# A change to a kernel

A Trainium2 kernel in raw Bass for eight cores. Each change is traced through the code before it is run; then its result is given, and at the end why.

## The inputs

From the reference program:

~~~python
kernel_name = 'mk_seq_postln_d1_jaxref_1024_0634b2'
def setup_inputs(seed: int = 0):
    np.random.seed(seed)
    _w = jnp.asarray
    def _L0_attn_setup():
        import jax, jax.numpy as jnp
        import numpy as np
        B, S, E, H, D = (2, 2048, 1024, 16, 64)
        key = jax.random.key(seed)
        ks = jax.random.split(key, 9)
        sc = 0.02
        return {'x': jax.random.normal(ks[0], (B, S, E), dtype=jnp.float32), 'Wq': jax.random.normal(ks[1], (H, E, D), dtype=jnp.float32) * sc, 'bq': jax.random.normal(ks[2], (H, D), dtype=jnp.float32) * sc, 'Wk': jax.random.normal(ks[3], (H, E, D), dtype=jnp.float32) * sc, 'bk': jax.random.normal(ks[4], (H, D), dtype=jnp.float32) * sc, 'Wv': jax.random.normal(ks[5], (H, E, D), dtype=jnp.float32) * sc, 'bv': jax.random.normal(ks[6], (H, D), dtype=jnp.float32) * sc, 'Wo': jax.random.normal(ks[7], (E, E), dtype=jnp.float32) * sc, 'bo': jax.random.normal(ks[8], (E,), dtype=jnp.float32) * sc}
    _L0_attn_in = _L0_attn_setup()
    def _L0_ffn_setup():
        import jax, jax.numpy as jnp
        import numpy as np
        DIM = 1024
        HIDDEN = 3072
        SCALE = 1.0 / 127.0
        def _dequant(w_int, dtype):
            return w_int.astype(dtype) * jnp.asarray(SCALE, dtype)
        key = jax.random.key(seed)
        k_x, k_g, k_u, k_d = jax.random.split(key, 4)
        x = jax.random.normal(k_x, (4, 2048, DIM), dtype=jnp.float32)
        w_gate = jax.random.randint(k_g, (HIDDEN, DIM), -127, 128, dtype=jnp.int32)
        w_up = jax.random.randint(k_u, (HIDDEN, DIM), -127, 128, dtype=jnp.int32)
        w_down = jax.random.randint(k_d, (DIM, HIDDEN), -127, 128, dtype=jnp.int32)
        return {'x': x, 'w_gate': w_gate, 'w_up': w_up, 'w_down': w_down}
    _L0_ffn_in = _L0_ffn_setup()
    _d = {
        "L0_attn_x": _L0_attn_in["x"],
        "L0_attn_Wq": _L0_attn_in["Wq"],
        "L0_attn_bq": _L0_attn_in["bq"],
        "L0_attn_Wk": _L0_attn_in["Wk"],
        "L0_attn_bk": _L0_attn_in["bk"],
        "L0_attn_Wv": _L0_attn_in["Wv"],
        "L0_attn_bv": _L0_attn_in["bv"],
        "L0_attn_Wo": _L0_attn_in["Wo"],
        "L0_attn_bo": _L0_attn_in["bo"],
        "L0_ffn_w_gate": _L0_ffn_in["w_gate"],
        "L0_ffn_w_up": _L0_ffn_in["w_up"],
        "L0_ffn_w_down": _L0_ffn_in["w_down"],
    }
    _x0 = _d["L0_attn_x"]
    _d["L0_attn_x"] = jax.random.normal(jax.random.fold_in(jax.random.key(seed), 1), (4, 4096, 1024), dtype=_x0.dtype)
    del _x0
    return _d
~~~

## The kernel

This version passes the check below. Parts that the changes do not touch are left out, as marked.

~~~python
import numpy as np
import ml_dtypes
from contextlib import ExitStack
import concourse.bass as bass
import concourse.mybir as mybir
from concourse.bass_utils import run_bass_kernel_spmd
F32 = mybir.dt.float32
BF16 = mybir.dt.bfloat16
I32 = mybir.dt.int32
AF = mybir.ActivationFunctionType
ALU = mybir.AluOpType
SEQ, EMB, NHEAD, DHEAD, HID = 4096, 1024, 16, 64, 3072
NPAIR, NEC, NHC = 8, 8, 24
NQ = 2048
NTC = SEQ // 128
# ... lines 16 to 23 stand in the diff
class Plan:
    def __init__(self):
        self.tiles = []
        self.blocks = []
# ... lines 28 to 38 stand in the diff
                c = 8 * t
                own = [[(kc, 0, 512)] for kc in range(c + 1)]
                own += [[(c + 1, 0, 448), (c + 7, 448, 64)], [(c + 2, 0, 384), (c + 6, 384, 128)],
                        [(c + 3, 0, 320), (c + 5, 320, 192)], [(c + 4, 0, 256)]]
                first = len(self.tiles)
                for i, pieces in enumerate(own):
                    if i >= c:
                        self.masked[len(self.tiles)] = len(self.masked)
# ... lines 47 to 171 stand in the diff
            for qt in range(8 * half, 8 * half + 8):
                self._unit('Y', qt, 0)
                if qt % 8:
                    self.dve.append(('N', 16 + qt - 1))
                self._unit('Y', qt, 1)
                self.act.append(('R', 16 + qt))
            self.dve.append(('N', 16 + qt))
    def _new(self, *unit):
        self.unit_no[unit] = len(self.units)
        self.units.append(unit)
# ... lines 182 to 188 stand in the diff
def build():
    nc = bass.Bass("TRN2", target_bir_lowering=False)
    es = ExitStack()
    d = {}
    for name, shape, dt in [
        ('x', (8, 128, NEC, 512), F32), ('xq', (NQ, EMB), F32),
# ... lines 195 to 205 stand in the diff
    es.enter_context(nc.sbuf_tensor('arena', [128, 207 * KB], mybir.dt.uint8))
    def place(name, kb, shape, dt):
        return nc.alloc_sbuf_tensor_at(name, list(shape), dt, offset=SBUF0 + int(kb * KB))
    o_allT = place('o_allT', 0, [128, NPAIR, NQ], BF16)
    x1T = place('x1T', 0, [128, NEC, NQ], BF16)
    xT = place('xT', 32, [128, NEC, SEQ], BF16)
    x1 = place('x1', 32, [128, 16, EMB], BF16)
# ... lines 213 to 241 stand in the diff
    st = place('st', 206.78125, [128, 2, 2, 6], F32)
    mv = place('mv', 206.875, [128, 2, 2], F32)
    ln_sb = place('ln_sb', 206.90625, [128, 2, 1], F32)
# ... lines 245 to 254 stand in the diff
    ntile = len(plan.tiles)
    def sem(name):
# ... lines 257 to 263 stand in the diff
    sem_wv = [sem(f'sem_wv{i}') for i in range(2)]
    sem_wo = sem('sem_wo')
    sem_wgu = [sem(f'sem_wgu{i}') for i in range(4)]
    sem_wd = sem('sem_wd')
    sem_xq = [sem(f'sem_xq{i}') for i in range(2)]
    sem_unit = sem('sem_unit')
    sem_ev = sem('sem_ev')
    sem_s = sem('sem_s')
# ... lines 272 to 279 stand in the diff
    sem_mv = sem('sem_mv')
    sem_ln = sem('sem_ln')
    sem_rs = sem('sem_rs')
    sem_n = sem('sem_n')
    sem_g = sem('sem_g')
    sem_u = sem('sem_u')
# ... lines 286 to 299 stand in the diff
                    sp.wait_ge(sem_unit, plan.done('V', 3, 15))
                else:
                    sp.wait_ge(sem_ev, plan.done('W', qt - 2, 1))
                sp.dma_start(xq_sb[:, qt % 2], d['xq'][qt * 128:(qt + 1) * 128]).then_inc(
                    sem_xq[qt % 2], 16)
            for j in range(16):
                sp.wait_ge(sem_n, 16 + j + 1)
                sp.dma_start(y[j * 128:(j + 1) * 128], y2[:, j % NY2]).then_inc(sem_y[j % NY2], 16)
            for i in range(NY2):
                sp.wait_ge(sem_y[i], 16 * (16 // NY2))
        @block.gpsimd
        def _(pool):
            def load_qk(p):
                if p >= 2:
                    pool.wait_ge(sem_unit, plan.done('K', p - 2, 7))
                    pool.wait_ge(sem_unit, plan.done('Q', p - 2, 3))
                pool.dma_start(wk_sb[:, p % 2], d['wk'][p]).then_inc(sem_wk[p % 2], 16)
                pool.dma_start(wq_sb[:, p % 2], d['wq'][p]).then_inc(sem_wq[p % 2], 16)
            def load_v(g):
                if g >= 2:
                    pool.wait_ge(sem_unit, plan.done('V', g - 2, 15))
                pool.dma_start(wv_sb[:, g % 2], d['wv'][g]).then_inc(sem_wv[g % 2], 16)
            def load_x(b):
                pool.dma_start(xT[:, :, b * 512:(b + 1) * 512], d['x'][b]).then_inc(sem_xin[b], 16)
            def add_bias(qt):
                pool.wait_ge(sem_xq[qt % 2], 16 * (qt // 2 + 1))
                pool.tensor_add(xq_sb[:, qt % 2], xq_sb[:, qt % 2], bo_sb[:]).then_inc(sem_xqb, 1)
            def load_gu(i):
                if i >= 4:
                    pool.wait_ge(sem_u, 2 * (i - 3))
# ... lines 330 to 340 stand in the diff
            for b in range(2, 8):
# ... lines 342 to 351 stand in the diff
            add_bias(1)
            pool.wait_ge(sem_unit, plan.done('K', 7, 7))
            pool.wait_ge(sem_unit, plan.done('Q', 7, 3))
            for i in range(4):
                load_gu(i)
            for qt in range(2, 16):
# ... lines 358 to 364 stand in the diff
                               d['wd'][:, 4 * c:4 * c + 4]).then_inc(sem_wd, 16)
                load_gu(8 + c)
            for i in range(14, 2 * NHC):
# ... lines 368 to 415 stand in the diff
                _, qt, half = unit
                if qt % 8 == 0 and half == 0:
                    pe.wait_ge(sem_h, 48 * (qt // 8 + 1))
                    pe.wait_ge(sem_wd, 16 * 6)
                for hc in range(NHC):
                    inst = pe.matmul(ps[:], hT[:, hslot(hc), (qt % 8) * 128:(qt % 8 + 1) * 128],
# ... lines 422 to 424 left out
            def scores(g):
                p, t, pieces, _, place = plan.tiles[g]
                if place == 0:
                    pe.wait_ge(sem_ev, plan.done('K', p, 2 * t + 1))
                    pe.wait_ge(sem_ev, plan.done('Q', p, t))
                if g >= 2:
                    pe.wait_ge(sem_exp, g - 1)
                for kc, c0, n in pieces:
                    for h in range(2):
                        r = slice(64 * h, 64 * h + 64)
                        inst = pe.matmul(ps_s[g % 2][:, h, c0:c0 + n],
                                         K2T[r, p % 2, kc * 128:(kc + 1) * 128],
# ... lines 437 to 480 stand in the diff
                q1 = (w // 48) * 1024 + half * 512
                if w < 2:
                    pe.wait_ge(sem_exp, ntile - 1 + w)
                if half == 0:
                    pe.wait_ge(sem_wgu[i % 4], 32 * (i // 4 + 1))
                if hc == 0:
                    pe.wait_ge(sem_ev, plan.done('T', q1 // 128 + 3))
                if w >= 2:
                    pe.wait_ge(sem_silu, w - 1)
                for ec in range(NEC):
                    inst = pe.matmul(bank[:, 0, :], wgb[:, i % 4, ec, :], x1T[:, ec, q1:q1 + 512],
                                     start=(ec == 0), stop=(ec == NEC - 1))
                inst.then_inc(sem_g, 1)
                if w >= 2:
                    pe.wait_ge(sem_h, w - 1)
                for ec in range(NEC):
# ... lines 497 to 537 stand in the diff
                    act.wait_ge(sem_mv, no + 1)
                    act.activation(ln_sb[:, no % 2], mv[:, no % 2, 1:2], AF.Ln,
                                   bias=eps_sb[:]).then_inc(sem_ln, 1)
                    act.wait_ge(sem_ln, no + 1)
# ... lines 542 to 550 left out
        def _(dve):
            def project(unit, ps):
                kind, a, i = unit
                if kind == 'K':
                    dve.tensor_scalar(K2T[:, a % 2, i * 512:(i + 1) * 512], ps[:],
                                      bk_sb[:, a:a + 1], None, ALU.add).then_inc(sem_ev, 1)
                elif kind == 'Q':
# ... lines 558 to 576 stand in the diff
                    dve.wait_ge(sem_bn, 2 * norm + 2)
                    dve.bn_aggr(mv[:, norm % 2, :], st[:, norm % 2]).then_inc(sem_mv, 1)
            def rows_out(unit, ps, no):
                _, qt, half = unit
                cols = slice(half * 512, (half + 1) * 512)
                if half == 0:
                    dve.wait_ge(sem_xqb, qt + 1)
                    if qt >= 2:
                        dve.wait_ge(sem_n, qt - 1)
                dve.tensor_add(y1[:, qt % 2, cols], ps[:], xq_sb[:, qt % 2, cols]).then_inc(sem_ev, 1)
                dve.wait_ge(sem_ev, no + 1)
                statistics(y1[:, qt % 2, cols], half, qt)
            def down(unit, ps, no):
                _, qt, half = unit
                cols = slice(half * 512, (half + 1) * 512)
                if half == 0 and qt >= NY2:
                    dve.wait_ge(sem_y[qt % NY2], 16 * (qt // NY2))
                dve.scalar_tensor_tensor(y2[:, qt % NY2, cols], ps[:], FS2, x1[:, qt, cols],
# ... lines 595 to 608 stand in the diff
                        dve.tensor_copy(x1T[:, :, qt * 128:(qt + 1) * 128],
                                        ps[:].bitcast(BF16).rearrange("p (e k) -> p e k", k=128)
                                        ).then_inc(sem_ev, 1)
                    elif unit[0] == 'Y':
# ... lines 613 to 615 left out
                elif what == 'M':
                    dve.wait_ge(sem_exp, no + 1)
                    for kc, c0, n in plan.tiles[no][2]:
                        part = PT[:, no % NSLOT, :, c0:c0 + 64]
                        inst = dve.tensor_mul(part, part,
# ... lines 621 to 633 stand in the diff
                        src, dst = y1[:, no % 2], x1[:, no]
                    else:
                        src = dst = y2[:, (no - 16) % NY2]
                    dve.tensor_scalar(dst, src, mv[:, no % 2, 0:1], rs[:, no % 2],
                                      ALU.subtract, ALU.mult).then_inc(sem_n, 1)
                else:
# ... lines 640 to 642 left out
                    if no == 48:
                        dve.wait_ge(sem_unit, plan.done('Y', 7, 1))
# ... lines 645 to 648 left out
def _prep_shared(inp):
    bf = ml_dtypes.bfloat16
# ... lines 651 to 654 left out
    bq = np.asarray(inp['L0_attn_bq'], np.float32)
    bk = np.asarray(inp['L0_attn_bk'], np.float32)
    bv = np.asarray(inp['L0_attn_bv'], np.float32)
    bo = np.asarray(inp['L0_attn_bo'], np.float32)
# ... lines 659 to 668 left out
    sh = {}
# ... lines 670 to 672 left out
    v1 = vfm.reshape(NEC, 128, EMB).transpose(1, 0, 2)
    sh['wv'] = np.ascontiguousarray(
        v1.reshape(128, NEC, 4, 256).transpose(2, 0, 1, 3))
    sh['wo'] = np.ascontiguousarray(Wo.reshape(NPAIR, 128, EMB).transpose(1, 0, 2))
# ... lines 677 to 693 stand in the diff
    return np.concatenate([np.arange(128 * c + 64 * r, 128 * c + 64 * r + 64) for c in range(NTC)])
def _key_order(r):
    own = np.arange(64 * r, 64 * r + 64)
    return np.concatenate([own, (own + 64) % 128])
def _mask(r):
    keys, rows = _key_order(r), np.arange(64 * r, 64 * r + 64)
    return np.ascontiguousarray((keys[:, None] <= rows[None, :]).astype(ml_dtypes.bfloat16))
def kernel(**inputs):
    inp = {k: np.asarray(v) for k, v in inputs.items()}
    x = np.asarray(inp['L0_attn_x'], np.float32)
    sh = _prep_shared(inp)
# ... lines 705 to 720 left out
~~~

## The check

Each version is built for the chip and then run in the instruction-level simulator with its race detector on. The run must end, and the outputs must be finite and agree with the reference within bounds. A version can fail by a data race, a semaphore race, a deadlock, NaN or inf, wrong values, a read of memory that it has not written, or a refusal by the build. The simulator fills memory that was never written with NaN and refuses most reads of bytes that still belong to an earlier tile. The race detector takes semaphore waits and drains, with what follows from them, as order. Queue order serves between TensorE's matmuls and transposes, except in the row-tile case below; on another engine it does not order a compute instruction's write after an earlier compute instruction's read, whatever the distance. It also counts as data races, when nothing orders them, two engines on one PSUM bank and 32-partition quadrant, reads included; two matmuls from different row tiles of one tiling mode into one bank and quadrant; and two Pool instructions in which different Q7 cores both read or both write the same 16 partitions, the cores being counted from each operand's start partition. A wait on an engine's compute instruction covers its earlier compute instructions. Most reads of SBUF or PSUM bytes last written under another tensor's name are refused, padding included.

## Change 1, to the kernel above

~~~diff
--- before.py
+++ after.py
@@ -16,8 +16,9 @@
 SCALE = 0.125
 FS2 = 1.0 / (127.0 * 127.0)
 EPS = 1e-5
-NSLOT = 8
+NSLOT = 7
 LAG = 3
+GAP = 1.5
 NY2 = 4
 SBUF0 = 16512
 KB = 1024
@@ -28,11 +29,10 @@
         self.block_tiles = []
         self.units = []
         self.unit_no = {}
+        self.row_units = []
         self.pe = []
         self.act = []
         self.dve = []
-        self.batches = []
-        self.batch_of = {}
         self.masked = {}
         for p in range(NPAIR):
             for t in range(4):
@@ -47,125 +47,112 @@
                     self.tiles.append((p, t, pieces, sum(x[2] for x in pieces), i))
                 self.blocks.append((p, t))
                 self.block_tiles.append(range(first, len(self.tiles)))
+        self._first_units()
         self._attention()
         self._network()
-    def _attention(self):
-        due = {}
-        for b, own in enumerate(self.block_tiles):
-            for i in range(0, len(own), 2):
-                group = list(own[i:i + 2])
-                n = len(self.batches)
-                self.batches.append((b, group))
-                self.batch_of.update(dict.fromkeys(group, n))
-                due.setdefault(min(group[-1] + LAG, len(self.tiles) - 1), []).append(n)
+    def _first_units(self):
         for i in range(8):
             self._unit('K', 0, i)
-            for g in range(2):
-                self._unit('V', g, 2 * i)
-                self._unit('V', g, 2 * i + 1)
+            self._unit('V', 0, 2 * i)
+            self._unit('V', 0, 2 * i + 1)
             if i % 2:
                 self._unit('Q', 0, i // 2)
-        steps, sums, held = [], [], None
-        norms = {}
-        for g, (p, t, _, _, place) in enumerate(self.tiles):
-            if t == 0 and place == 0:
-                steps = self._beside_pair(p)
-                in_pair = 0
-            self.pe.append(('S', g))
-            self.act.append(('X', g))
-            for qt in norms.get(g - 2, ()):
-                self.act.append(('R', qt))
-            for m in (g - 1, g) if g == len(self.tiles) - 1 else (g - 1,):
-                if m in self.masked:
-                    self.dve.append(('M', m))
-            for qt in norms.get(g - 3, ()):
-                self.dve.append(('N', qt))
-            for n in due.get(g, ()):
-                self.pe.append(('PV', n))
-                b, group = self.batches[n]
-                if group[-1] == self.block_tiles[b][-1]:
-                    self.dve.append(('D', b))
-                    sums.append((b, g))
-            in_pair += 1
-            if in_pair % 2 or in_pair == 68:
-                while True:
-                    waiting = sums and sums[0][1] < g
-                    between = not steps or steps[0][1][-1] == 0
-                    if waiting and between:
-                        self._unit('B', sums.pop(0)[0])
-                    elif not steps or (steps[0][0] > in_pair and not waiting):
-                        break
-                    if not steps or (between and steps[0][0] > in_pair):
-                        break
-                    _, (*unit, step) = steps.pop(0)
-                    if step == 0:
-                        held = self._new(*unit)
-                    self.pe.append(('U', held, step, step))
-                    if step == 7:
-                        self.dve.append(('E', held))
-                        if unit[0] == 'W' and unit[2] == 1:
-                            norms.setdefault(g, []).append(unit[1])
-        assert not steps
-        for g, some in norms.items():
-            last = len(self.tiles) - 1
-            if g + 2 > last:
-                self.act.extend(('R', qt) for qt in some)
-            if g + 3 > last:
-                self.dve.extend(('N', qt) for qt in some)
-        for b, _ in sums:
-            self._unit('B', b)
-    def _beside_pair(self, p):
-        def spread(units, first, last):
-            steps = [u + (i,) for u in units for i in range(8)]
-            return [(first + (last - first) * n // len(steps), s) for n, s in enumerate(steps)]
-        nxt = [('K', p + 1, i) for i in range(8)] + [('Q', p + 1, i) for i in range(4)]
-        g = p // 2 + 1
-        if p < 2:
-            return spread(nxt, 1, 66)
-        if p < 6 and p % 2 == 0:
-            return spread(nxt + [('V', g, i) for i in range(8)], 1, 66)
-        if p < 6:
-            return spread([('V', g, i) for i in range(8, 16)] + nxt, 1, 66)
-        if p == 6:
-            return spread(nxt[:4] + nxt[8:10], 1, 66)
-        def rows(qts, behind):
-            out = []
-            for qt in qts:
-                out += [('W', qt, 0), ('W', qt, 1)]
-                if qt >= behind:
-                    out.append(('T', qt - behind))
-            return out
-        pair = [('K', 7, i) for i in range(4, 8)] + [('Q', 7, i) for i in range(2, 4)]
-        return (spread(pair, 1, 14) + spread(rows(range(0, 4), 1), 14, 28) +
-                spread(rows(range(4, 8), 1), 28, 49) + spread(rows(range(8, 12), 1), 49, 67))
+            if 1 <= i <= 4:
+                self._unit('V', 1, i - 1)
+    def _attention(self):
+        slots = self._slots()
+        n = len(self.tiles)
+        steps = []
+        for k, (first, last) in enumerate(slots):
+            steps += [(first + (last - first) * e / 8, k, e) for e in range(8)]
+        norms, parts = {}, []
+        for g in range(n + LAG):
+            b4 = g - LAG
+            if b4 >= 0 and b4 < n - LAG:
+                self.pe.append(('PV', (b4, b4 % 2)))
+            if g < n:
+                self.pe.append(('S', g))
+                self.act.append(('X', g))
+                for qt in norms.pop(g - 2, ()):
+                    self.act.append(('R', qt))
+                    norms.setdefault(-g - 1, []).append(qt)
+                self._steps(steps, g + 0.5, norms, g)
+                if g - 1 in self.masked:
+                    self.dve.append(('M', g - 1))
+                if parts:
+                    self.dve.append(('B', parts.pop(0)))
+                for qt in norms.pop(-g, ()):
+                    self.dve.append(('N', qt))
+                if b4 >= 0:
+                    if b4 < n - LAG:
+                        self.pe.append(('PV', (b4, 1 - b4 % 2)))
+                    self._block_end(b4, parts)
+                self._steps(steps, g + 1, norms, g)
+        self.dve.append(('M', n - 1))
+        self._steps(steps, 2 * n, norms, n - 1)
+        for some in norms.values():
+            self.act.extend(('R', qt) for qt in some if ('R', qt) not in self.act)
+            self.dve.extend(('N', qt) for qt in some)
+        for qt in range(4):
+            self._unit('T', qt)
+        for g in range(n - LAG, n):
+            self.pe.append(('PV', (g, g % 2)))
+            self._unit('T', 4 + g - (n - LAG))
+            self.pe.append(('PV', (g, 1 - g % 2)))
+            self._block_end(g, parts)
+        self._unit('T', 7)
+    def _block_end(self, g, parts):
+        p, t, _, _, _ = self.tiles[g]
+        b = 4 * p + t
+        if g == self.block_tiles[b][-1]:
+            self.dve.append(('D', b))
+            parts.extend((b, i) for i in range(4))
+            if b == len(self.blocks) - 1:
+                self.dve.extend(('B', x) for x in parts)
+    def _steps(self, steps, now, norms, g):
+        while steps and steps[0][0] < now:
+            _, k, e = steps.pop(0)
+            self.pe.append(('R', (k, e)))
+            if e == 7 and k:
+                no = self.row_units[k - 1]
+                self.dve.append(('E', no))
+                if self.units[no][0] == 'W' and self.units[no][2] == 1:
+                    norms.setdefault(g, []).append(self.units[no][1])
+    def _slots(self):
+        def kq(p):
+            return [('K', p, 0), ('K', p, 1), ('Q', p, 0), ('K', p, 2), ('K', p, 3), ('Q', p, 1),
+                    ('K', p, 4), ('K', p, 5), ('Q', p, 2), ('K', p, 6), ('K', p, 7), ('Q', p, 3)]
+        def v(g, first, last):
+            return [('V', g, i) for i in range(first, last)]
+        beside = [(0, 68, kq(1) + v(1, 4, 10)), (68, 136, v(1, 10, 16) + kq(2)),
+                  (136, 204, kq(3) + v(2, 0, 6)), (204, 272, v(2, 6, 12) + kq(4)),
+                  (272, 340, v(2, 12, 16) + kq(5) + v(3, 0, 2)), (340, 408, v(3, 2, 8) + kq(6)),
+                  (408, 440, v(3, 8, 16)), (440, 476, kq(7)[:9]), (476, 490, kq(7)[9:]),
+                  (492, 540, [('W', qt, half) for qt in range(8) for half in range(2)])]
+        slots = []
+        for first, last, units in beside:
+            each = (last - first) / len(units)
+            for i, unit in enumerate(units):
+                self.row_units.append(self._new(*unit))
+                slots.append((first + each * i, first + each * (i + 1) - GAP))
+        slots.append((last, last + 1))
+        return slots
     def _network(self):
         def waves(*ws):
             for w in ws:
                 self.pe.append(('G', w))
                 self.act.append(('G', w))
                 self.dve.append(('H', w))
-        def project(*qts):
-            for qt in qts:
-                self._unit('W', qt, 0)
-                self._unit('W', qt, 1)
-        def stats(*norms):
-            self.act.extend(('R', n) for n in norms)
-            self.dve.extend(('N', n) for n in norms)
-        def transpose(*qts):
-            for qt in qts:
-                self._unit('T', qt)
         waves(0, 1, 2)
-        project(12)
-        transpose(11)
-        project(13)
-        stats(12, 13)
-        waves(3, 4)
-        transpose(12, 13)
-        project(14, 15)
-        stats(14, 15)
-        waves(5, 6)
-        transpose(14, 15)
-        waves(*range(7, 48))
+        for qt in range(8, 16):
+            self._unit('W', qt, 0)
+            self._unit('W', qt, 1)
+            self.act.append(('R', qt))
+            waves(2 * qt - 13)
+            self.dve.append(('N', qt))
+            waves(2 * qt - 12)
+            self._unit('T', qt)
+        waves(*range(19, 48))
         for half in range(2):
             if half:
                 waves(*range(48, 96))
@@ -182,7 +169,7 @@
         return self.unit_no[unit]
     def _unit(self, *unit):
         u = self._new(*unit)
-        self.pe.append(('U', u, 0, 7))
+        self.pe.append(('U', u))
         self.dve.append(('E', u))
     def done(self, *unit):
         return self.unit_no[unit] + 1
@@ -195,11 +182,10 @@
         ('wq', (NPAIR, 128, NEC, 128), F32), ('wk', (NPAIR, 128, NEC, 128), F32),
         ('wv', (4, 128, NEC, 256), F32), ('wo', (128, NPAIR, EMB), F32),
         ('bq', (128, NPAIR), F32), ('bk', (128, NPAIR), F32),
-        ('bo', (128, EMB), F32), ('bv', (128, EMB), F32),
+        ('bo', (128, EMB), F32), ('bv', (128, 4, 256), F32),
         ('wg', (NHC, 128, NEC, 128), I32), ('wu', (NHC, 128, NEC, 128), I32),
         ('wd', (128, NHC, EMB), I32),
         ('mk', (128, 64), BF16), ('ident', (128, 128), BF16),
-        ('ones_col', (128, 32), BF16), ('pick', (128, 128), BF16),
     ]:
         d[name] = nc.dram_tensor(name, list(shape), dt, kind="ExternalInput").ap()
     y = nc.dram_tensor('y', [NQ, EMB], F32, kind="ExternalOutput").ap()
@@ -213,29 +199,25 @@
     y2 = place('y2', 64, [128, NY2, EMB], F32)
     wgb = place('wgb', 80, [128, 4, NEC, 128], BF16)
     wub = place('wub', 88, [128, 4, NEC, 128], BF16)
-    V2 = place('V2', 96, [128, 2, NTC, 256], BF16)
+    V2 = place('V2', 96, [128, 2, NTC, 2, 3, 64], BF16)
     wo_sb = place('wo_sb', 96, [128, NPAIR, EMB], BF16)
     hT = place('hT', 96, [128, NHC, 1024], BF16)
-    K2T = place('K2T', 128, [128, 2, SEQ], BF16)
-    Q2T = place('Q2T', 144, [128, 2, NQ], BF16)
+    K2T = place('K2T', 144, [128, 2, SEQ], BF16)
+    y1 = place('y1', 144, [128, 2, EMB], F32)
     wd_sb = place('wd_sb', 144, [128, NHC, EMB], BF16)
-    wq_sb = place('wq_sb', 152, [128, 2, NEC, 128], BF16)
-    wk_sb = place('wk_sb', 156, [128, 2, NEC, 128], BF16)
-    wv_sb = place('wv_sb', 160, [128, 2, NEC, 256], BF16)
-    xq_sb = place('xq_sb', 160, [128, 2, EMB], F32)
-    PT = place('PT', 168, [128, NSLOT, 2, 512], BF16)
-    y1 = place('y1', 184, [128, 2, EMB], F32)
-    bv_sb = place('bv_sb', 192, [128, EMB], F32)
+    Q2T = place('Q2T', 160, [128, 2, NQ], BF16)
+    bo_sb = place('bo_sb', 160, [128, EMB], F32)
+    wq_sb = place('wq_sb', 168, [128, 2, NEC, 128], BF16)
+    wk_sb = place('wk_sb', 172, [128, 2, NEC, 128], BF16)
+    wv_sb = place('wv_sb', 176, [128, 2, NEC, 256], BF16)
+    xq_sb = place('xq_sb', 176, [128, 2, EMB], F32)
+    PT = place('PT', 184, [128, NSLOT, 2, 512], BF16)
     gs = place('gs', 192, [128, 2, 512], BF16)
-    bo_sb = place('bo_sb', 196, [128, EMB], F32)
-    o_sb = place('o_sb', 200, [128, 512], F32)
+    o_sb = place('o_sb', 198, [128, 2, 512], F32)
     rb_sb = place('rb_sb', 202, [128, 512], F32)
-    den_sb = place('den_sb', 204, [128, 512], BF16)
-    zeros = place('zeros', 205, [128, 512], BF16)
-    pick_sb = place('pick_sb', 206, [128, 128], BF16)
-    ident = place('ident_sb', 206.25, [128, 128], BF16)
-    mask_sb = place('mask_sb', 206.5, [128, 64], BF16)
-    onescol = place('onescol', 206.625, [128, 32], BF16)
+    bv_sb = place('bv_sb', 204, [128, 2, 256], F32)
+    ident = place('ident_sb', 206, [128, 128], BF16)
+    mask_sb = place('mask_sb', 206.25, [128, 64], BF16)
     bq_sb = place('bq_sb', 206.6875, [128, NPAIR], F32)
     bk_sb = place('bk_sb', 206.71875, [128, NPAIR], F32)
     eps_sb = place('eps_sb', 206.75, [128, 1], F32)
@@ -245,10 +227,9 @@
     rs = place('rs', 206.9375, [128, 2, 1], F32)
     ps_s = [es.enter_context(nc.psum_tensor(f'ps_s{i}', [128, 2, 512], F32)) for i in range(2)]
     ps_u = [es.enter_context(nc.psum_tensor(f'ps_u{i}', [128, 512], F32)) for i in range(2)]
-    ps_o = es.enter_context(nc.psum_tensor('ps_o', [128, 512], F32))
-    ps_den = es.enter_context(nc.psum_tensor('ps_den', [128, 512], F32))
-    def own(ec, qt):
-        return xT[:, ec, qt * 1024:(qt + 1) * 1024].rearrange("p (c k) -> p c k", k=128)[:, :, 0:64]
+    ps_o = es.enter_context(nc.psum_tensor('ps_o', [128, 2, 512], F32))
+    def own(ec, qt, part):
+        return xT[part, ec, qt * 1024:(qt + 1) * 1024].rearrange("p (c k) -> p c k", k=128)[:, :, 0:64]
     def hslot(hc):
         return (hc + 8) % NHC
     plan = Plan()
@@ -257,7 +238,8 @@
         return es.enter_context(nc.semaphore(name))
     sem_const = sem('sem_const')
     sem_bo = sem('sem_bo')
-    sem_zero = sem('sem_zero')
+    sem_bv = sem('sem_bv')
+    sem_set = sem('sem_set')
     sem_xin = [sem(f'sem_xin{i}') for i in range(8)]
     sem_wk = [sem(f'sem_wk{i}') for i in range(2)]
     sem_wq = [sem(f'sem_wq{i}') for i in range(2)]
@@ -272,8 +254,9 @@
     sem_exp = sem('sem_exp')
     sem_mask = sem('sem_mask')
     sem_pv = sem('sem_pv')
-    sem_den = sem('sem_den')
     sem_o = sem('sem_o')
+    sem_sum = sem('sem_sum')
+    sem_rb = sem('sem_rb')
     sem_on = sem('sem_on')
     sem_xqb = sem('sem_xqb')
     sem_bn = sem('sem_bn')
@@ -286,14 +269,18 @@
     sem_silu = sem('sem_silu')
     sem_h = sem('sem_h')
     sem_y = [sem(f'sem_y{i}') for i in range(NY2)]
-    consts = [('bq', bq_sb), ('bk', bk_sb), ('bv', bv_sb), ('mk', mask_sb), ('pick', pick_sb),
-              ('ones_col', onescol), ('ident', ident)]
+    consts = [('bq', bq_sb), ('bk', bk_sb), ('mk', mask_sb),
+              ('ident', ident)]
     with nc.Block() as block:
         @block.sync
         def _(sp):
             for name, dst in consts:
                 sp.dma_start(dst[:], d[name]).then_inc(sem_const, 16)
-            sp.wait_ge(sem_xin[7], 16)
+            sp.dma_start(bv_sb[:], d['bv'][:, 0:2]).then_inc(sem_const, 16)
+            for g in range(2, 4):
+                sp.wait_ge(sem_ev, plan.done('V', g - 2, 15))
+                sp.dma_start(bv_sb[:, g % 2], d['bv'][:, g]).then_inc(sem_bv, 16)
+            sp.wait_ge(sem_s, plan.block_tiles[4 * 6 + 3][-1] + 1)
             sp.dma_start(bo_sb[:], d['bo']).then_inc(sem_bo, 16)
             for qt in range(16):
                 if qt < 2:
@@ -330,11 +317,11 @@
                 hc = i % NHC
                 pool.dma_start(wgb[:, i % 4], d['wg'][hc]).then_inc(sem_wgu[i % 4], 16)
                 pool.dma_start(wub[:, i % 4], d['wu'][hc]).then_inc(sem_wgu[i % 4], 16)
-            pool.memset(zeros[:], 0.0).then_inc(sem_zero, 1)
-            pool.memset(eps_sb[:], EPS).then_inc(sem_zero, 1)
             pool.dma_start(wk_sb[:, 0], d['wk'][0]).then_inc(sem_wk[0], 16)
             load_x(0)
             load_v(0)
+            pool.memset(V2[:, :, :, :, 1, :], 1.0).then_inc(sem_set, 1)
+            pool.memset(eps_sb[:], EPS).then_inc(sem_set, 1)
             load_x(1)
             load_v(1)
             pool.dma_start(wq_sb[:, 0], d['wq'][0]).then_inc(sem_wq[0], 16)
@@ -342,10 +329,12 @@
                 load_x(b)
             load_qk(1)
             load_v(2)
+            load_qk(2)
+            load_qk(3)
             load_v(3)
-            for p in range(2, NPAIR):
+            for p in range(4, NPAIR):
                 load_qk(p)
-            pool.wait_ge(sem_pv, plan.batch_of[plan.block_tiles[4 * 5 + 3][-1]] + 1)
+            pool.wait_ge(sem_pv, plan.block_tiles[4 * 5 + 3][-1] + 1)
             pool.dma_start(wo_sb[:], d['wo']).then_inc(sem_wo, 16)
             pool.wait_ge(sem_bo, 16)
             add_bias(0)
@@ -358,7 +347,7 @@
                 add_bias(qt)
             for i in range(4, 8):
                 load_gu(i)
-            pool.wait_ge(sem_pv, len(plan.batches))
+            pool.wait_ge(sem_pv, ntile)
             pool.wait_ge(sem_n, 16)
             for c in range(6):
                 pool.dma_start(wd_sb[:, 4 * c:4 * c + 4],
@@ -368,48 +357,68 @@
                 load_gu(i)
         @block.tensor
         def _(pe):
-            def project(unit, ps, span):
+            def project(unit, ps, e, rows, **where):
                 kind, a, i = unit
-                if kind == 'K' and span[0] == 0:
+                first = rows.start == 0
+                if kind == 'K':
+                    inst = pe.matmul(ps[:], wk_sb[rows, a % 2, e, :], xT[rows, e, i * 512:(i + 1) * 512],
+                              start=(first and e == 0), stop=(e == 7), skip_group_check=True, **where)
+                elif kind == 'Q':
+                    inst = pe.matmul(ps[:].rearrange("p (c k) -> p c k", k=64), wq_sb[rows, a % 2, e, :],
+                              own(e, i, rows), start=(first and e == 0), stop=(e == 7),
+                              skip_group_check=True, **where)
+                elif kind == 'V':
+                    c, h = 2 * i + e // 4, e // 4
+                    for ec in (2 * (e % 4), 2 * (e % 4) + 1):
+                        inst = pe.matmul(ps[:, h * 256:(h + 1) * 256], xT[rows, ec, c * 128:(c + 1) * 128],
+                                  wv_sb[rows, a % 2, ec, :], start=(first and h == 0 and ec == 0),
+                                  stop=(ec == 7), skip_group_check=True, **where)
+                else:
+                    qt, half = a, i
+                    inst = pe.matmul(ps[:], o_allT[rows, e, qt * 128:(qt + 1) * 128],
+                              wo_sb[rows, e, half * 512:(half + 1) * 512],
+                              start=(first and e == 0), stop=(e == 7), skip_group_check=True, **where)
+                return inst
+            def inputs(unit):
+                kind, a, i = unit
+                if kind == 'K':
                     pe.wait_ge(sem_wk[a % 2], 16 * (a // 2 + 1))
                     if a == 0:
                         pe.wait_ge(sem_xin[i], 16)
-                if kind == 'Q' and span[0] == 0 and i == 0:
+                elif kind == 'Q':
                     pe.wait_ge(sem_wq[a % 2], 16 * (a // 2 + 1))
-                if kind == 'V' and span[0] == 0 and i == 0:
+                elif kind == 'V':
                     pe.wait_ge(sem_wv[a % 2], 16 * (a // 2 + 1))
-                for ec in range(span[0], span[1] + 1):
-                    if kind == 'K':
-                        inst = pe.matmul(ps[:], wk_sb[:, a % 2, ec, :],
-                                         xT[:, ec, i * 512:(i + 1) * 512],
-                                         start=(ec == 0), stop=(ec == 7))
-                    elif kind == 'Q':
-                        inst = pe.matmul(ps[:].rearrange("p (c k) -> p c k", k=64),
-                                         wq_sb[:, a % 2, ec, :], own(ec, i),
-                                         start=(ec == 0), stop=(ec == 7))
-                    else:
-                        c, h = 2 * i + ec // 4, ec // 4
-                        for e in (2 * (ec % 4), 2 * (ec % 4) + 1):
-                            inst = pe.matmul(ps[:, h * 256:(h + 1) * 256],
-                                             xT[:, e, c * 128:(c + 1) * 128],
-                                             wv_sb[:, a % 2, e, :],
-                                             start=(e == 0), stop=(e == 7))
+                else:
+                    pe.wait_ge(sem_wo, 16)
+                    pe.wait_ge(sem_on, 2 * (4 * 7 + a // 4 + 1))
+            def bank_free(no):
+                if no >= 2:
+                    pe.wait_ge(sem_ev, no - 1)
+            def whole(no):
+                bank_free(no)
+                inputs(plan.units[no])
+                for e in range(8):
+                    inst = project(plan.units[no], ps_u[no % 2], e, slice(0, 128))
                 return inst
-            def rows_out(unit, ps, span):
-                _, qt, half = unit
-                if span[0] == 0:
-                    pe.wait_ge(sem_wo, 16)
-                    pe.wait_ge(sem_on, 4 * 7 + qt // 4 + 1)
-                for hdc in range(span[0], span[1] + 1):
-                    inst = pe.matmul(ps[:], o_allT[:, hdc, qt * 128:(qt + 1) * 128],
-                                     wo_sb[:, hdc, half * 512:(half + 1) * 512],
-                                     start=(hdc == 0), stop=(hdc == 7))
-                return inst
-            def transposed(qt, ps, span):
-                if span[0] == 0:
-                    pe.wait_ge(sem_n, qt + 1)
+            def slot_step(k, e):
+                lower = plan.row_units[k] if k < len(plan.row_units) else None
+                upper = plan.row_units[k - 1] if k else None
+                if lower is not None:
+                    if e == 0:
+                        bank_free(lower)
+                        inputs(plan.units[lower])
+                    project(plan.units[lower], ps_u[lower % 2], e, slice(0, 64),
+                            tile_position=(0, 0))
+                if upper is not None:
+                    inst = project(plan.units[upper], ps_u[upper % 2], e, slice(64, 128),
+                                   tile_position=(64, 0))
+                    if e == 7:
+                        inst.then_inc(sem_unit, 1)
+            def transposed(qt, ps):
+                pe.wait_ge(sem_n, qt + 1)
                 out = ps[:].bitcast(BF16).rearrange("p (e k) -> p e k", k=128)
-                for ec in range(span[0], span[1] + 1):
+                for ec in range(NEC):
                     inst = pe.transpose(out[:, ec, :], x1[:, qt, ec * 128:(ec + 1) * 128], ident[:])
                 return inst
             def down(unit, ps):
@@ -437,44 +446,29 @@
                                          Q2T[r, p % 2, (t + 1) * 512 - n:(t + 1) * 512],
                                          start=True, stop=True, tile_position=(64 * h, 0))
                 inst.then_inc(sem_s, 1)
-            def products(n):
-                b, group = plan.batches[n]
-                p, t = plan.blocks[b]
-                last = plan.block_tiles[b][-1]
-                if plan.tiles[group[0]][4] == 0:
-                    pe.wait_ge(sem_ev, plan.done('V', p // 2, 15))
-                    if b:
-                        pe.wait_ge(sem_o, b)
-                        pe.wait_ge(sem_den, b)
-                for g in group:
+            def products(g, second):
+                p, t, pieces, _, place = plan.tiles[g]
+                b = 4 * p + t
+                first_pass = second == g % 2
+                if first_pass:
+                    if place == 0:
+                        pe.wait_ge(sem_ev, plan.done('V', p // 2, 4 * t + 3))
+                        if b:
+                            pe.wait_ge(sem_o, b)
                     if g in plan.masked:
                         pe.wait_ge(sem_mask, plan.masked[g] + 1)
                     else:
                         pe.wait_ge(sem_exp, g + 1)
-                    for kc, c0, n in plan.tiles[g][2]:
-                        for h in range(2):
-                            v0 = (p % 2) * 128 + 64 * h
-                            pe.matmul(ps_o[64 * h:64 * h + 64, 512 - n:512],
-                                      V2[:, (p // 2) % 2, kc, v0:v0 + 64],
-                                      PT[:, g % NSLOT, h, c0:c0 + n],
-                                      start=(kc == 0), stop=(g == last),
-                                      tile_position=(0, 64 * h), skip_group_check=True)
-                for g in group:
-                    place = plan.tiles[g][4]
-                    for kc, c0, n in plan.tiles[g][2]:
-                        for h in range(2):
-                            r = 64 * h + 32 * (place % 2)
-                            inst = pe.matmul(ps_den[r:r + 32, 512 - n:512], onescol[:],
-                                             PT[:, g % NSLOT, h, c0:c0 + n],
-                                             start=(place < 2 and n == 512), stop=(g == last),
-                                             tile_position=(0, r), skip_group_check=True)
-                    if t == 0 and place == 0:
-                        for h in range(2):
-                            r = 64 * h + 32
-                            inst = pe.matmul(ps_den[r:r + 32, :], onescol[:], zeros[:],
-                                             start=True, stop=False,
-                                             tile_position=(0, r), skip_group_check=True)
-                inst.then_inc(sem_pv, 1)
+                for kc, c0, n in pieces:
+                    for r0, h in ((0, second), (64, 1 - second)):
+                        rows = slice(r0, r0 + 64)
+                        v = V2[rows, (p // 2) % 2, kc, p % 2, h:h + 2, :]
+                        inst = pe.matmul(ps_o[:, h, 512 - n:512], v.rearrange("k s d -> k (s d)"), PT[rows, g % NSLOT, h, c0:c0 + n],
+                                         start=(first_pass and place == 0),
+                                         stop=(g == plan.block_tiles[b][-1] and not first_pass),
+                                         tile_position=(r0, 0), skip_group_check=True)
+                if not first_pass:
+                    inst.then_inc(sem_pv, 1)
             def wave(w):
                 i, half = w // 2, w % 2
                 bank, hc = ps_s[w % 2], i % NHC
@@ -497,41 +491,37 @@
                     inst = pe.matmul(bank[:, 1, :], wub[:, i % 4, ec, :], x1T[:, ec, q1:q1 + 512],
                                      start=(ec == 0), stop=(ec == NEC - 1))
                 inst.then_inc(sem_u, 1)
-            pe.wait_ge(sem_const, 16 * len(consts))
-            pe.wait_ge(sem_zero, 2)
-            for what, no, *span in plan.pe:
+            pe.wait_ge(sem_const, 16 * (len(consts) + 1))
+            pe.wait_ge(sem_set, 2)
+            for what, no in plan.pe:
                 if what == 'U':
                     unit, ps = plan.units[no], ps_u[no % 2]
-                    if span[0] == 0 and no >= 2:
-                        pe.wait_ge(sem_ev, no - 1)
-                    if unit[0] == 'B':
-                        pe.wait_ge(sem_den, unit[1] + 1)
-                        inst = pe.matmul(ps[:], pick_sb[:], den_sb[:], start=True, stop=True)
-                    elif unit[0] == 'W':
-                        inst = rows_out(unit, ps, span)
-                    elif unit[0] == 'T':
-                        inst = transposed(unit[1], ps, span)
+                    if unit[0] == 'T':
+                        bank_free(no)
+                        inst = transposed(unit[1], ps)
                     elif unit[0] == 'Y':
+                        bank_free(no)
                         inst = down(unit, ps)
                     else:
-                        inst = project(unit, ps, span)
-                    if span[1] == 7:
-                        inst.then_inc(sem_unit, 1)
+                        inst = whole(no)
+                    inst.then_inc(sem_unit, 1)
+                elif what == 'R':
+                    slot_step(*no)
                 elif what == 'S':
                     scores(no)
                 elif what == 'PV':
-                    products(no)
+                    products(*no)
                 else:
                     wave(no)
         @block.scalar
         def _(act):
-            act.wait_ge(sem_zero, 2)
+            act.wait_ge(sem_set, 2)
             for what, no in plan.act:
                 if what == 'X':
                     cols = plan.tiles[no][3]
                     act.wait_ge(sem_s, no + 1)
                     if no >= NSLOT:
-                        act.wait_ge(sem_pv, plan.batch_of[no - NSLOT] + 1)
+                        act.wait_ge(sem_pv, no - NSLOT + 1)
                     act.activation(PT[:, no % NSLOT, :, 0:cols], ps_s[no % 2][:, :, 0:cols], AF.Exp,
                                    scale=SCALE).then_inc(sem_exp, 1)
                 elif what == 'R':
@@ -558,19 +548,34 @@
                     dve.tensor_scalar(Q2T[:, a % 2, i * 512:(i + 1) * 512], ps[:],
                                       bq_sb[:, a:a + 1], None, ALU.add).then_inc(sem_ev, 1)
                 else:
-                    bias = bv_sb[:, a * 256:(a + 1) * 256].unsqueeze(1)
-                    dve.tensor_add(V2[:, a % 2, 2 * i:2 * i + 2, :],
-                                   ps[:].rearrange("p (c f) -> p c f", c=2),
-                                   bias.broadcast_to([128, 2, 256])).then_inc(sem_ev, 1)
-            def normalised(b, ps, no):
+                    bias = bv_sb[:, a % 2].rearrange("p (s d) -> p s d", d=64)
+                    if i == 0 and a >= 2:
+                        dve.wait_ge(sem_bv, 16 * (a - 1))
+                    src = ps[:].rearrange("p (c s d) -> p c s d", c=2, d=64)
+                    for pair in range(2):
+                        f = slice(2 * pair, 2 * pair + 2)
+                        inst = dve.tensor_add(
+                            V2[:, a % 2, 2 * i:2 * i + 2, pair, 0:3:2, :], src[:, :, f, :],
+                            bias[:, f, :].unsqueeze(1).broadcast_to([128, 2, 2, 64]))
+                    inst.then_inc(sem_ev, 1)
+            def normalised(b, part):
                 p, t = plan.blocks[b]
-                if b:
-                    dve.wait_ge(sem_on, b)
-                dve.reciprocal(rb_sb[:], ps[:]).then_inc(sem_ev, 1)
-                dve.wait_ge(sem_ev, no + 1)
-                dve.wait_ge(sem_o, b + 1)
-                dve.tensor_mul(o_allT[:, p, t * 512:(t + 1) * 512], o_sb[:],
-                               rb_sb[:]).then_inc(sem_on, 1)
+                low, high = slice(0, 64), slice(64, 128)
+                if part == 0:
+                    dve.wait_ge(sem_o, b + 1)
+                    if b:
+                        dve.wait_ge(sem_on, 2 * b)
+                    dve.tensor_copy(rb_sb[low, :], o_sb[high, 0, :]).then_inc(sem_sum, 1)
+                    dve.tensor_copy(rb_sb[high, :], o_sb[low, 1, :]).then_inc(sem_sum, 1)
+                elif part < 3:
+                    cols = slice((part - 1) * 256, part * 256)
+                    dve.wait_ge(sem_sum, 2 * (b + 1))
+                    dve.reciprocal(rb_sb[:, cols], rb_sb[:, cols]).then_inc(sem_rb, 1)
+                else:
+                    dve.wait_ge(sem_rb, 2 * (b + 1))
+                    for h, rows in enumerate((low, high)):
+                        dve.tensor_mul(o_allT[rows, p, t * 512:(t + 1) * 512], o_sb[rows, h, :],
+                                       rb_sb[rows, :]).then_inc(sem_on, 1)
             def statistics(row, half, norm):
                 dve.bn_stats(st[:, norm % 2, half, :], row).then_inc(sem_bn, 1)
                 if half == 1:
@@ -595,14 +600,12 @@
                                          ALU.mult, ALU.add).then_inc(sem_ev, 1)
                 dve.wait_ge(sem_ev, no + 1)
                 statistics(y2[:, qt % NY2, cols], half, 16 + qt)
-            dve.wait_ge(sem_const, 16 * len(consts))
+            dve.wait_ge(sem_const, 16 * (len(consts) + 1))
             for what, no in plan.dve:
                 if what == 'E':
                     unit, ps = plan.units[no], ps_u[no % 2]
                     dve.wait_ge(sem_unit, no + 1)
-                    if unit[0] == 'B':
-                        normalised(unit[1], ps, no)
-                    elif unit[0] == 'W':
+                    if unit[0] == 'W':
                         rows_out(unit, ps, no)
                     elif unit[0] == 'T':
                         qt = unit[1]
@@ -621,13 +624,12 @@
                                               mask_sb[:].unsqueeze(1).broadcast_to([128, 2, 64]))
                     inst.then_inc(sem_mask, 1)
                 elif what == 'D':
-                    done = plan.batch_of[plan.block_tiles[no][-1]] + 1
-                    dve.wait_ge(sem_pv, done)
+                    dve.wait_ge(sem_pv, plan.block_tiles[no][-1] + 1)
                     if no:
-                        dve.wait_ge(sem_unit, plan.done('B', no - 1))
-                        dve.wait_ge(sem_on, no)
-                    dve.tensor_copy(den_sb[:], ps_den[:]).then_inc(sem_den, 1)
+                        dve.wait_ge(sem_on, 2 * no)
                     dve.tensor_copy(o_sb[:], ps_o[:]).then_inc(sem_o, 1)
+                elif what == 'B':
+                    normalised(*no)
                 elif what == 'N':
                     dve.wait_ge(sem_rs, no + 1)
                     if no < 16:
@@ -677,17 +679,12 @@
     sh['bq'] = np.ascontiguousarray(bq.reshape(NPAIR, 128).T)
     sh['bk'] = np.ascontiguousarray(bk.reshape(NPAIR, 128).T)
     sh['bo'] = np.ascontiguousarray(np.broadcast_to(bo.reshape(1, EMB), (128, EMB)))
-    sh['bv'] = np.ascontiguousarray(np.broadcast_to(bv.reshape(1, EMB), (128, EMB)))
+    sh['bv'] = np.ascontiguousarray(np.broadcast_to(bv.reshape(1, 4, 256), (128, 4, 256)))
     sh['wg'] = np.ascontiguousarray(
         wg.reshape(NHC, 128, NEC, 128).transpose(0, 3, 2, 1))
     sh['wu'] = np.ascontiguousarray(
         wu.reshape(NHC, 128, NEC, 128).transpose(0, 3, 2, 1))
     sh['wd'] = np.ascontiguousarray(wd.T.reshape(NHC, 128, EMB).transpose(1, 0, 2))
-    sh['ones_col'] = np.ones((128, 32), bf)
-    pick = np.zeros((128, 128), bf)
-    pick[0:64:32, 0:64] = 1
-    pick[64:128:32, 64:128] = 1
-    sh['pick'] = pick
     sh['ident'] = np.eye(128, dtype=bf)
     return sh
 def own_rows(r):
~~~

### Trace

1. Hunks in order.
 - Constants: `NSLOT` 8→7, `GAP = 1.5`. PT is now seven slots.
 - `Plan`: batches go, `row_units` arrives. `_first_units`, `_attention`, `_steps` and `_slots` rebuild the queues; `_network` is reordered.
 - Inputs: `bv` becomes (128, 4, 256); `ones_col` and `pick` go.
 - Layout: V2 is 48 KiB with a middle block of ones; K2T, Q2T, weights, PT, y1, bo and o_sb move. PSUM: `ps_o` is two banks, `ps_den` is gone.
 - Semaphores: `sem_bv`, `sem_set`, `sem_sum`, `sem_rb` in; `sem_zero`, `sem_den` out.
 - Sync and Pool: two late bv loads, later bo load, memset of ones.
 - PE: `project` by halves of 64 rows, `slot_step`, `products(g, second)` in row tiles.
 - ACT and DVE: per-tile `sem_pv`, V bias into strided V2, `normalised` in four parts.

2. Space. PT holds 7·2048 B from 184 KiB and ends at 198. o_sb is 4 KiB, 198 to 202; rb_sb to 204; bv_sb to 206; ident to 206.25; mask to 206.375. V2 is 2·32·2·3·64·2 = 49152 B, 96 to 144. PSUM is 4 + 2 + 2 = 8 banks. All of it fits.

3. Reused bytes. wo_sb (96 to 112) lies on V2 slot 0, last read by pair 5; Pool waits `sem_pv` for that block. bo_sb (160) lies on Q2T slot 0, last read by pair 6; sync waits `sem_s` for its last tile. y1 (144 to 152) lies on K2T slot 0; a W unit waits `sem_on` of a pair 7 block, which follows pair 6's scores. The suspicion of a stale reader closes on those waits.

4. Are the ones in V2 written before PE reads them? `pool.memset(V2[:, :, :, :, 1, :], 1.0).then_inc(sem_set, 1)` and `pe.wait_ge(sem_set, 2)` close it. DVE writes only `0:3:2`, and products wait for the matching V unit. With h=0 the stationary is values then ones, so sums land on partitions 64–127; with h=1 they land on 0–63. `normalised` copies exactly those halves into rb_sb, so the arithmetic agrees.

5. Order inside the parts. The copies raise `sem_sum` to 2(b+1), the two reciprocals raise `sem_rb` to 2(b+1), and the multiplies raise `sem_on`. The next D waits `sem_on >= 2*no` before overwriting o_sb. A block ends at g, its four parts run at g+1 to g+4, and the shortest next block is 5 tiles, so no D precedes its predecessor's parts.

6. Row units. In slot k the lower half of unit k (row tile 0) uses `ps_u[lower % 2]` and the upper half of unit k-1 (row tile 64) uses the other bank. Is lower k ordered before upper k in the next slot? At e=0 of slot k+1, `bank_free(lower)` waits `sem_ev` for unit k-1. Its evacuation waited `sem_unit` from the upper e=7 matmul, which was issued after lower e=7 of unit k. That closes the interior slots.

7. The last slot has `lower = None`, so no `bank_free` runs. The tile count is 8·(5+13+21+29) = 544. The last W unit's slot is 537 to 538.5, its e=7 at 538.3125, after S(538). The closing slot starts at 540, after S(540). S(540) waits `sem_exp >= 539`, that is exp(538), which depends on S(538), issued before that lower e=7. PV(537) waits only `sem_exp >= 538`. Neither covers it, so lower and upper of that unit meet in one bank unordered.

8. Now `products`. Each tile makes two passes. For tile 0, first pass `second = 0`: row tile 0 writes bank `ps_o[:, 0]`, row tile 64 writes bank `ps_o[:, 1]`. Second pass `second = 1`: row tile 0 writes `ps_o[:, 1]`, row tile 64 writes `ps_o[:, 0]`. Both outputs cover 128 partitions and the same columns, so the passes meet in the same bank and quadrants from different row tiles.

9. What orders the two passes? In `_attention` at g=3 the PE queue is PV(0, 0), S(3), steps, PV(0, 1). The second pass has no wait, since waits sit under `if first_pass`. S(3) waits `sem_exp >= 2`, exp(1), which depends on S(1), issued before the first pass. Could `slot_step` supply a wait? Slot 0 spans 0 to 2.28 and is finished; slot 1 starts at 68/18 = 3.78, after the 3.5 limit. So nothing stands between them. `sem_pv` is raised only after the second pass.

10. Could queue order serve? Under the check it does not serve across row tiles of one tiling mode in one bank and quadrant. The Trainium skill (page on PSUM) says that different row tiles cannot access one bank at the same time and that software must synchronise them, the error being a collision. S(3) in between writes other banks and gives distance, not a wait. Its row-tile-64 matmul follows the first pass's row-tile-64 matmul, but links nothing to row tile 0 of the second pass.

11. A middle tile: at g=203, PV(200) first pass then S(203), which waits exp(201); that again precedes the first pass. A slot start with `bank_free` may fall between the passes, yet its chain reaches only the preceding slot's upper e=7, which may be older than this first pass. From one tile to the next the mapping agrees: tile 0's second pass and tile 1's first both have `second = 1`. So, among consecutive passes, the exposed pair is inside each tile. The trailing PVs have a T unit between, with its own waits, but they come much later.

12. `sem_bv`: sync issues the g=2 load after V(0,15), then the g=3 load after V(1,15), both on one semaphore. DVE waits 16 for g=2. Nothing waits for the g=2 load before the g=3 load is issued, and the Trainium skill (page on DMA) warns that two in-flight DMAs sharing one semaphore can fill each other's count. This is a possible semaphore race, met later than tile 0.

13. Deadlock check: W(0,0) at 492 needs `sem_on >= 58`, block 28, whose last PV (tile 480) is at g=483 with parts to 487. W(4,0) at 516 needs block 29, tile 493, PV at 496. No cycle. exp(no) waits PV(no-7), issued at no-4; fine.

14. Ranking: the two passes of `products` meet in each `ps_o` bank from different row tiles with no wait, already at tile 0 and on every schedule. The closing row slot repeats the same fault near tile 540, and `sem_bv` is a later, second kind. The forecast is a data race on a PSUM bank.

Verdict before the run: it fails with a data race (chance of passing: 15 in 100).

### Result

The version failed with a data race.

~~~text
PsumBankConflict: PSUM bank conflict (core 0): PE WRITE(ps_o) and the earlier PE WRITE(ps_o) both use PSUM bank 7, partitions 0-31, and nothing orders them: the earlier instruction is PE instruction #436 and engine PE is only synchronized with PE instructions through #426. PSUM collision: two Tensor Engine matmuls from different row tiles (stationary operands at SBUF partitions 64 and 0, tiling mode 64x128) write the same PSUM bank quadrant (partitions 0-127 and 0-127) without ordering. The PE array runs different row tiles of one tiling mode concurrently; on trn2 this is NRT error 1004 (PSUM_COLLISION) at 4 or more fp32 columns per matmul and silently wrong sums at 1-2 columns.
Prior Instruction I-905 :  PE Matmult out=[dt.float32@ps_o_set+512:[[1024, 128], [1, 512]]] in=[dt.bfloat16@PT_62_set+459264:[[7168, 64], [1, 512]], dt.bfloat16@V2_50_set+1572928:[[24576, 64], [1, 128]]] start_tensor_calc=True stop_tensor_calc=False tile_size=(64, 128) tile_position=(64, 0) 
Current Instruction I-911 :  PE Matmult out=[dt.float32@ps_o_set+512:[[1024, 128], [1, 512]]] in=[dt.bfloat16@PT_62_set+512:[[7168, 64], [1, 512]], dt.bfloat16@V2_50_set+64:[[24576, 64], [1, 128]]] start_tensor_calc=False stop_tensor_calc=False tile_size=(64, 128) tile_position=(0, 0) 
~~~

## Trying a fix

Steps 8 and 9: #436 (I-905) is tile 0's first-pass write from row 64 into `ps_o[:, 1]`; I-911 is the second pass from row 0, with PE synchronized only through #426. A wait between passes is needed; steps 7 and 12 are mended too.

~~~diff
--- before.py
+++ after.py
@@ -239,5 +239,7 @@
     sem_const = sem('sem_const')
     sem_bo = sem('sem_bo')
-    sem_bv = sem('sem_bv')
+    sem_bv = [sem(f'sem_bv{i}') for i in range(2)]
+    sem_pass = sem('sem_pass')
+    sem_low = sem('sem_low')
     sem_set = sem('sem_set')
     sem_xin = [sem(f'sem_xin{i}') for i in range(8)]
@@ -280,5 +282,5 @@
             for g in range(2, 4):
                 sp.wait_ge(sem_ev, plan.done('V', g - 2, 15))
-                sp.dma_start(bv_sb[:, g % 2], d['bv'][:, g]).then_inc(sem_bv, 16)
+                sp.dma_start(bv_sb[:, g % 2], d['bv'][:, g]).then_inc(sem_bv[g % 2], 16)
             sp.wait_ge(sem_s, plan.block_tiles[4 * 6 + 3][-1] + 1)
             sp.dma_start(bo_sb[:], d['bo']).then_inc(sem_bo, 16)
@@ -346,6 +348,6 @@
             for qt in range(2, 16):
                 add_bias(qt)
-            for i in range(4, 8):
-                load_gu(i)
+                if qt >= 10:
+                    load_gu(qt - 6)
             pool.wait_ge(sem_pv, ntile)
             pool.wait_ge(sem_n, 16)
@@ -353,6 +355,6 @@
                 pool.dma_start(wd_sb[:, 4 * c:4 * c + 4],
                                d['wd'][:, 4 * c:4 * c + 4]).then_inc(sem_wd, 16)
-                load_gu(8 + c)
-            for i in range(14, 2 * NHC):
+                load_gu(10 + c)
+            for i in range(16, 2 * NHC):
                 load_gu(i)
         @block.tensor
@@ -409,7 +411,11 @@
                         bank_free(lower)
                         inputs(plan.units[lower])
-                    project(plan.units[lower], ps_u[lower % 2], e, slice(0, 64),
-                            tile_position=(0, 0))
+                    inst = project(plan.units[lower], ps_u[lower % 2], e, slice(0, 64),
+                                   tile_position=(0, 0))
+                    if e == 7:
+                        inst.then_inc(sem_low, 1)
                 if upper is not None:
+                    if e == 0:
+                        pe.wait_ge(sem_low, k)
                     inst = project(plan.units[upper], ps_u[upper % 2], e, slice(64, 128),
                                    tile_position=(64, 0))
@@ -460,4 +466,6 @@
                     else:
                         pe.wait_ge(sem_exp, g + 1)
+                else:
+                    pe.wait_ge(sem_pass, g + 1)
                 for kc, c0, n in pieces:
                     for r0, h in ((0, second), (64, 1 - second)):
@@ -468,6 +476,5 @@
                                          stop=(g == plan.block_tiles[b][-1] and not first_pass),
                                          tile_position=(r0, 0), skip_group_check=True)
-                if not first_pass:
-                    inst.then_inc(sem_pv, 1)
+                inst.then_inc(sem_pass if first_pass else sem_pv, 1)
             def wave(w):
                 i, half = w // 2, w % 2
@@ -551,5 +558,5 @@
                     bias = bv_sb[:, a % 2].rearrange("p (s d) -> p s d", d=64)
                     if i == 0 and a >= 2:
-                        dve.wait_ge(sem_bv, 16 * (a - 1))
+                        dve.wait_ge(sem_bv[a % 2], 16)
                     src = ps[:].rearrange("p (c s d) -> p c s d", c=2, d=64)
                     for pair in range(2):
~~~

`sem_pass` orders each tile's passes, `sem_low` each unit's halves, including the closing slot; both wait only on earlier PE work. Two bv semaphores end the shared count. A hidden deadlock also goes: wave 8 needed `load_gu(4)`, queued behind `add_bias(13)`, which needs W(11) after wave 8. Loads 4 to 9 now follow `add_bias(10)` to `add_bias(15)`, before the `sem_n` wait. Another hidden fault in the rebuilt queues remains the main risk. Chance of passing: 77 in 100.

The patched version passed the check.

The run confirms that the whole patch passes; it was not run on a chip. The waits on `sem_pass` and `sem_low` cure the bank fault, giving up any overlap of a tile's two passes; for every row unit but the first and the last, `sem_low` repeats order already there. The race on `sem_bv` and the deadlock at `load_gu(4)` follow from the code, but no run showed either failure or tested its mend alone.

## Why change 1 failed

The rule is in the stated check, and the Trainium skill's PSUM page agrees: writes from different row tiles of one tiling mode to one bank and quadrant need a synchronisation, because queue order does not serve there. Before the change the matmuls into `ps_o` took all 128 rows and were split in column tiles, `tile_position=(0, 64 * h)`, so no two row tiles met in it.

On a chip the hazard is real, since 512 columns exceed the 4 at which error 1004 comes. Whether these two would overlap is unclear: S(3)'s matmuls lie between them (not run).

The trace in hindsight. The forecast was right, by the real cause; steps 8 to 10 decided it. The result settles the doubt of step 10 about queue order.

Step 6 closes too much. Its chain fails for the first row unit: slot 0 has no upper half, so at slot 1 `bank_free` reaches only the last unit of `_first_units`, issued before slot 0, and S(3)'s wait reaches S(1), issued before steps e=4 to 7 of slot 0. The two halves of that unit therefore also meet in one `ps_u` bank unordered, just after the reported pair (not run).

Step 13's "No cycle" is false by the code. It stops at the attention queues: in the reordered `_network`, wave 8 comes before W(11), while its weights stand on Pool behind `add_bias(13)`, which needs W(11) (not run).

The result does not settle step 7, the closing row slot, or step 12, `sem_bv`; neither was reached. The patched version has neither: `pe.wait_ge(sem_low, k)` orders the halves of each row unit, and `sem_bv` becomes one semaphore per slot.

To carry over. When matmuls from different row tiles of one tiling mode write one PSUM bank and quadrant, look for a wait that covers the last write by the other row tile; a queue position or unrelated matmuls in between do not count as order under this check.
